# A change to a kernel

A Trainium2 kernel in raw Bass. Each change is traced through the code before it is run; then its result is given, and at the end why.

## The inputs

The reference program's inputs, by name, type and shape:

~~~text
L0_attn_x: float32 [8, 1024, 256]
L0_attn_norm_w: float32 [256]
L0_attn_in_proj_w: float32 [1288, 256]
L0_attn_conv_w: float32 [512, 4]
L0_attn_conv_b: float32 [512]
L0_attn_A_log: float32 [8]
L0_attn_D: float32 [8]
L0_attn_dt_bias: float32 [8]
L0_attn_out_proj_w: float32 [256, 512]
L0_ffn_in_proj_w: float32 [768, 256]
L0_ffn_in_proj_b: float32 [768]
L0_ffn_out_w: float32 [256, 256]
L0_ffn_out_b: float32 [256]
L0_ffn_ln1_g: float32 [256]
L0_ffn_ln1_b: float32 [256]
L0_ffn_router_w: float32 [8, 256]
L0_ffn_router_b: float32 [8]
L0_ffn_w1: float32 [8, 256, 256]
L0_ffn_b1: float32 [8, 256]
L0_ffn_w2: float32 [8, 256, 256]
L0_ffn_b2: float32 [8, 256]
L0_ffn_ln2_g: float32 [256]
L0_ffn_ln2_b: float32 [256]
~~~

## The kernel

This version passes the check below. Parts that the changes do not touch are left out, as marked.

~~~python
from contextlib import ExitStack
import concourse.bass as bass
from concourse import mybir
F32 = mybir.dt.float32
BF16 = mybir.dt.bfloat16
I32 = mybir.dt.int32
ALU = mybir.AluOpType
ACT = mybir.ActivationFunctionType
AX = mybir.AxisListType
P = 128
ROWS, SEQ, DM = 8, 1024, 256
KC = DM // P
DI = 512
XB = DI // P
NST = 128
HD = 64
NH = DI // HD
TAPS = 4
# ... lines 19 to 23 left out
EXP = 8
EPS = 1e-5
RMS_EPS = 1e-6
PROJ = 2 * DI + 2 * NST + NH
COL_X, COL_C, COL_B = DI, 2 * DI, 2 * DI + NST
WTOK = NST + NH
# ... lines 30 to 46 left out
        self.schedule, self.eng, self.first, self.last, self.u = schedule, eng, first, last, u
        self.held = {}
        self.steady = all(self.runs(lag) for lag in schedule.lags) and first > max(schedule.lags)
    def runs(self, lag):
        return lag <= self.first and self.last < lag + self.schedule.units
# ... lines 52 to 59 left out
    def now(self, lag, per=1, n=0):
        if self.last < lag:
            return 0
        if self.first >= lag + self.schedule.units:
            return per * self.schedule.units
        return self._hold((lag, per, per + n), lambda u: (u - lag + 1) * per + n, per * self.schedule.units)
    def prev(self, lag, per=1, n=0):
        if self.last < lag:
            return 0
        if self.first >= lag + self.schedule.units:
            return per * self.schedule.units
        return self._hold((lag, per, n), lambda u: (u - lag) * per + n, per * self.schedule.units)
MAIN = Schedule([0, 1, 2, 3, 7, 8, 9], UNITS)
A1, A2, A3, B1, B2, B3, B4 = MAIN.lags
MLP = Schedule([0, 1, 2, 3, 4, 5, 6], SORTED // 2)
C1, C2, C3, C4, C5, C6, C7 = MLP.lags
RING = 8
ROW = DM + 1
TOKENS = ROWS * SEQ
def bank_free(pe, p, latest, *earlier):
    for sem, count in (latest,) if p.steady else (latest,) + earlier:
        pe.wait_ge(sem, count)
def program(nc, a):
    with ExitStack() as ctx:
# ... lines 84 to 87 left out
        def sem(name):
            return ctx.enter_context(nc.semaphore(name))
        w_in = sb("w_in", [P, KC, PROJ])
        w_out = sb("w_out", [P, XB, DM])
        w_qkv = sb("w_qkv", [P, KC, 3 * DM])
        w_o = sb("w_o", [P, KC, DM])
# ... lines 94 to 106 left out
        ln2_g = sb("ln2_g", [P, DM])
        ln2_b = sb("ln2_b", [P, DM])
        ident = sb("ident", [P, P])
        upto = sb("upto", [P, P])
        before = sb("before", [P, P])
# ... lines 112 to 128 left out
        xnT = sb("xnT", [P, KC, 2, P])
# ... lines 130 to 135 left out
        cv = sb("cv", [P, XB, 2, P])
        xhT = sb("xhT", [P, XB, 2, P])
# ... lines 138 to 144 left out
        sz = sb("sz", [P, 2, DI])
        em = sb("em", [P, 2, NH, P])
        xh = sb("xh", [P, 2, DI])
# ... lines 148 to 154 left out
        x0 = sb("x0", [P, 2, DM])
        s1 = sb("s1", [P, 2, DM])
        st_c = sb("st_c", [P, 2, 6])
        mv_c = sb("mv_c", [P, 2, 2])
        var_c = sb("var_c", [P, 2])
        rs_c = sb("rs_c", [P, 2])
        x1 = sb("x1", [P, 2, DM])
# ... lines 162 to 168 left out
        xb = sb("xb", [P, 2, DM])
# ... lines 170 to 180 left out
        cxT = sb("cxT", [P, KC, 2, P])
        x1r = sb("x1r", [P, 2, DM])
        mrb = sb("mrb", [P, 2, 2])
        x0b = sb("x0b", [P, 2, DM])
# ... lines 185 to 205 left out
        idx = sb("idx", [P, 2 * RING], I32)
# ... lines 207 to 210 left out
        pX = ps("pX", [P, 2, 512])
        pY = ps("pY", [P, 2, 512])
        pZ = ps("pZ", [P, 2, 512])
# ... lines 214 to 221 left out
        LN = 5
        ln_a, xn_ok, xnT_ps, xnT_sb, cbT_ps, cbT_sb = (sem(n) for n in ("ln_a", "xn_ok", "xnT_ps", "xnT_sb", "cbT_ps", "cbT_sb"))
        tok_ps, btok_sb, soft, xs_ps, xs_sb = (sem(n) for n in ("tok_ps", "btok_sb", "soft", "xs_ps", "xs_sb"))
        SOFT = 3
        halo_in, halo_out, conv, xhT_ok = (sem(n) for n in ("halo_in", "halo_out", "conv", "xhT_ok"))
# ... lines 227 to 230 left out
        z_ps, sz_ok, arg_ps, exp_ok = (sem(n) for n in ("z_ps", "sz_ok", "arg_ps", "exp_ok"))
        xh_ps, xh_sb, dtx_ok, wdtx_ok, dx_ok, m_ok = (sem(n) for n in ("xh_ps", "xh_sb", "dtx_ok", "wdtx_ok", "dx_ok", "m_ok"))
        inter_ps, intra_ps, st_ps, hdec, h_ok = (sem(n) for n in ("inter_ps", "intra_ps", "st_ps", "hdec", "h_ok"))
        yin_ok, ysum_ok, yd_ok, y_ok = (sem(n) for n in ("yin_ok", "ysum_ok", "yd_ok", "y_ok"))
        yT_ps, yT_sb, out_ps, x0_ok, s1_ok, ln_c, s1n_ok, x1_ok = (sem(n) for n in ("yT_ps", "yT_sb", "out_ps", "x0_ok", "s1_ok", "ln_c", "s1n_ok", "x1_ok"))
        ln_b, kept_ok, xb_ok, xbT_ps, xbT_sb, qkv_ps, qkv_sb = (sem(n) for n in ("ln_b", "kept_ok", "xb_ok", "xbT_ps", "xbT_sb", "qkv_ps", "qkv_sb"))
        qk_ok, sc_ok, mx_ok, scm_ok, e_ok, den_ok, rden_ok = (sem(n) for n in ("qk_ok", "sc_ok", "mx_ok", "scm_ok", "e_ok", "den_ok", "rden_ok"))
        pr_ok, pv_ok, cx_ok = (sem(n) for n in ("pr_ok", "pv_ok", "cx_ok"))
        cxT_ps, cxT_sb, ao_ps, mrb_ok, x0b_ok, x0o_ok, s2_ok = (sem(n) for n in ("cxT_ps", "cxT_sb", "ao_ps", "mrb_ok", "x0b_ok", "x0o_ok", "s2_ok"))
        ln_f, s2n_ok, hg_ok, hb_ok = (sem(n) for n in ("ln_f", "s2n_ok", "hg_ok", "hb_ok"))
        hT_ps, hT_sb, lg_ps, lg_sb = (sem(n) for n in ("hT_ps", "hT_sb", "lg_ps", "lg_sb"))
        route, onehot_ok, routed, r_exp, r_ps, idx_ok = (sem(n) for n in ("route", "onehot_ok", "routed", "r_exp", "r_ps", "idx_ok"))
        hs_in = [sem(f"hs_in{j}") for j in range(2)]
        scattered = [sem(f"scattered{j}") for j in range(2)]
        ha_in, h2_in, haT_ps, haT_sb, f1_ps, g_ok, gT_ps, gT_sb, f2_ps = (
            sem(n) for n in ("ha_in", "h2_in", "haT_ps", "haT_sb", "f1_ps", "g_ok", "gT_ps", "gT_sb", "f2_ps"))
        s3_ok, ln_g, s3n_ok, l2g_ok, l2b_ok, ln_h, y_fin = (
            sem(n) for n in ("s3_ok", "ln_g", "s3n_ok", "l2g_ok", "l2b_ok", "ln_h", "y_fin"))
        whose_ok, gathered, sum_ok, idx2_ok, idx3_ok, filled, out_sent = (
            sem(n) for n in ("whose_ok", "gathered", "sum_ok", "idx2_ok", "idx3_ok", "filled", "out_sent"))
        x_v = a["x"].rearrange("b (c p) d -> c p b d", p=P)
        x1_v = a["x1_d"][0:TOKENS, :].rearrange("(b c p) d -> c p b d", b=ROWS, p=P)
        h_v = a["h_d"].rearrange("(v r p) d -> v p r d", r=2, p=P)
        h_n = a["h_d"].rearrange("(n p) d -> p n d", p=P)
        sorted_n = a["sorted_d"].rearrange("(n p) d -> p n d", p=P)
        sorted_rows = a["sorted_d"].rearrange("(v r p) d -> v p r d", r=2, p=P)
        sorted_v = a["sorted_d"][:, 0:DM].rearrange("(v r p) d -> v p r d", r=2, p=P)
        def at(view, i):
            if isinstance(i, int):
                return view[i]
            return view[bass.ds(i, 1)].rearrange("o p r d -> (o p) r d")
        def x_unit(view, v):
# ... lines 263 to 266 left out
            return view[bass.ds(chunk, 1), :, bass.ds((v & 3) * 2, 2), :].rearrange("o p r d -> (o p) r d")
        def rows_of(v):
            return slice(2 * (v % PAIRS), 2 * (v % PAIRS) + 2) if isinstance(v, int) else bass.ds((v & 3) * 2, 2)
        def row_of(v, r):
            return slice(2 * (v % PAIRS) + r, 2 * (v % PAIRS) + r + 1) if isinstance(v, int) else bass.ds((v & 3) * 2 + r, 1)
        def slot_of(v, r):
            return slice(2 * (v % 8) + r, 2 * (v % 8) + r + 1) if isinstance(v, int) else bass.ds((v & 7) * 2 + r, 1)
        def group_of(v):
            return slice(ROWS * (v // 4 % 2), ROWS * (v // 4 % 2) + ROWS) if isinstance(v, int) else bass.ds(((v >> 2) & 1) * ROWS, ROWS)
        def unit_slice(v, n=1):
            return slice(v * n, v * n + n) if isinstance(v, int) else bass.ds(v * n, n)
# ... lines 278 to 280 left out
        def waits_apart(eng, *waits):
            for s, c in waits:
                eng.wait_ge(s, c)
            c = held_column.setdefault(tuple(w[0].name for w in waits), len(held_column))
            if eng.engine == mybir.EngineType.Pool:
                nc.gpsimd.tensor_tensor(pool_held[:, c:c + 1], half[:, 0:1], half[:, 0:1], ALU.mult)
            else:
                nc.vector.memset(dve_held[:, c:c + 1], 0.0)
        block = ctx.enter_context(nc.Block())
        @block.sync
        def _(sp):
# ... lines 292 to 298 left out
            sp.dma_start(w_in[:], a["w_in"]).then_inc(w_in_in, 16)
# ... lines 300 to 302 left out
            def body(p):
# ... lines 304 to 313 left out
                if p.runs(A3):
                    sp.wait_ge(x1_ok, p.now(A3))
                    sp.dma_start(x_unit(x1_v, p.unit(A3)), x1[:]).then_inc(x1_out, 16)
# ... lines 317 to 330 left out
            with sp.Fori(1, TILES // (2 * RING)) as i:
                for j in range(2):
                    sp.wait_ge(scattered[j], i * (16 * RING))
                    sp.dma_start(ring[:, RING * j:RING * (j + 1), 0:DM], h_n[:, bass.ds((2 * i + j) * RING, RING), :]).then_inc(hs_in[j], 16)
            for j in range(2):
                sp.wait_ge(scattered[j], 16 * (TILES // 2))
            def mlp(p):
# ... lines 338 to 340 left out
                if p.runs(C4):
                    sp.wait_ge(s3_ok, p.prev(C4))
                    sp.wait_ge(whose_ok, p.prev(C4))
                    sp.dma_start(xr_row[:], at(sorted_rows, p.unit(C4))).then_inc(h2_in, 16)
# ... lines 345 to 347 left out
        def _(pe):
            def transposes(out, src, cols):
                for c in range(cols):
                    for r in range(2):
                        mm = nc.tensor.transpose(out[:, c, r, :], src[:, r, c * P:(c + 1) * P], ident[:])
# ... lines 353 to 355 left out
            def project(out, lhs, weights, kn, start_col, cols):
                for k in range(kn):
                    mm = nc.tensor.matmul(out, lhs(k), weights[:, k, start_col:start_col + cols],
                                          start=(k == 0), stop=(k == kn - 1))
                return mm
            pe.wait_ge(consts, 1)
            pe.wait_ge(prep, 1)
            def args(p, r):
                for half_ in range(2):
                    nc.tensor.matmul(pY[:, half_, :], ident_h[:], future[:].unsqueeze(1).to_broadcast([P, 4, P]),
                                     start=True, stop=False, skip_group_check=True)
                    for i in range(4):
                        hd = 4 * half_ + i
                        mm = nc.tensor.matmul(pY[:, half_, i * P:(i + 1) * P], da[:, r, hd:hd + 1].to_broadcast([P, P]),
                                              upto[:], start=False, stop=(i == 3), skip_group_check=True)
                return mm
            def inter(p, r, out):
                return nc.tensor.matmul(out, cb[:, 0, r, :], state[:, row_of(p.unit(A2), r), :], start=True, stop=True)
            def intra(r, out):
                for hd in range(NH):
                    mm = nc.tensor.matmul(out[:, hd * HD:(hd + 1) * HD], em[:, r, hd, :],
                                          dtx[:, r, hd * HD:(hd + 1) * HD], start=True, stop=True)
                return mm
            def new_state(r, out):
                return nc.tensor.matmul(out, cb[:, 1, r, :], wdtx[:, r, :], start=True, stop=True)
            def body(p):
                if p.first == A3:
                    pe.wait_ge(w_in_2, 64)
                    pe.wait_ge(prep, 2)
                if p.runs(A2):
                    pe.wait_ge(da_ok, p.now(A2))
                    bank_free(pe, p, (yin_ok, p.prev(A2, 2)), (bc_sb, p.prev(A1)))
# ... lines 388 to 397 stand in the diff
                    transposes(pY[:, 0, :].rearrange("p (c r t) -> p c r t", c=2, r=2), cx, KC).then_inc(cxT_ps, 1)
                if p.runs(B4):
                    pe.wait_ge(hb_ok, p.now(B4))
# ... lines 401 to 406 stand in the diff
                if p.runs(A3):
                    pe.wait_ge(y_ok, p.now(A3))
                    bank_free(pe, p, (h_ok, p.prev(A2, 2)), (ysum_ok, p.prev(A2, 2)), (s2_ok, p.prev(B3)), (soft, p.prev(A1, SOFT)),
                              (btok_sb, p.prev(A1)), (s1_ok, p.prev(A3)))
                    if p.steady:
                        pe.wait_ge(ysum_ok, p.prev(A2, 2))
                    transposes(yT_v, y, XB).then_inc(yT_ps, 1)
                if p.runs(B4):
                    pe.wait_ge(hT_sb, p.now(B4))
                    for r in range(2):
                        mm = project(pW[:, r * EXP:(r + 1) * EXP], lambda k: hT[:, k, r, :], w_r, KC, 0, EXP)
                    mm.then_inc(lg_ps, 1)
                if p.runs(A2):
                    pe.wait_ge(xhT_ok, p.now(A2))
                    pe.wait_ge(sz_ok, p.now(A2))
                    for r in range(2):
                        for b in range(XB):
                            mm = nc.tensor.transpose(pX[:, r, b * P:(b + 1) * P], xhT[:, b, r, :], ident[:])
                    mm.then_inc(xh_ps, 1)
                if p.runs(A3):
                    pe.wait_ge(yT_sb, p.now(A3))
# ... lines 428 to 439 stand in the diff
                    transposes(pY[:, 1, :].rearrange("p (c r t) -> p c r t", c=2, r=2), xn, KC).then_inc(xnT_ps, 1)
                if p.runs(B1):
# ... lines 442 to 447 stand in the diff
                    for r in range(2):
                        mm = project(pZ[:, 0, r * WTOK:(r + 1) * WTOK], lambda k: xnT[:, k, r, :], w_in, KC, COL_B, WTOK)
                    mm.then_inc(tok_ps, 1)
                if p.runs(A2):
                    bank_free(pe, p, (xbT_sb, p.now(B1)), (xnT_sb, p.now(A1)), (exp_ok, p.prev(A2, 2, 1)))
                    args(p, 1).then_inc(arg_ps, 1)
                if p.runs(A1):
                    bank_free(pe, p, (lg_sb, p.now(B4)), (yin_ok, p.prev(A2, 2)), (cbT_sb, p.prev(A1)))
                    for m in range(2):
                        for k in range(KC):
                            mm = nc.tensor.matmul(pWt[:, m, :, :], w_in[:, k, COL_C + m * NST:COL_C + (m + 1) * NST],
                                                  xnT[:, k, :, :], start=(k == 0), stop=(k == KC - 1))
                    mm.then_inc(cbT_ps, 1)
                    bank_free(pe, p, (xh_sb, p.now(A2)), (qkv_sb, p.prev(B1, 2)), (xs_sb, p.prev(A1)))
                    for b in range(XB):
                        for k in range(KC):
                            mm = nc.tensor.matmul(xT_v[:, b, :, :], w_in[:, k, COL_X + b * P:COL_X + (b + 1) * P],
                                                  xnT[:, k, :, :], start=(k == 0), stop=(k == KC - 1))
                    mm.then_inc(xs_ps, 1)
                if p.runs(A1):
                    pe.wait_ge(cbT_sb, p.now(A1))
                    bank_free(pe, p, (decay, p.now(A2, DECAY)), (yin_ok, p.prev(A2, 2)), (bc_sb, p.prev(A1)))
                    for r in range(2):
                        mm = nc.tensor.matmul(pV[:, r * P:(r + 1) * P], cb_new[:, 1, r, :], cb_new[:, 0, r, :], start=True, stop=True)
                    mm.then_inc(bc_ps, 1)
                if p.runs(A2):
                    pe.wait_ge(h_ok, p.prev(A2, 2))
# ... lines 475 to 481 left out
                    intra(0, pZ[:, 0, :]).then_inc(intra_ps, 1)
                if p.runs(B1):
                    bank_free(pe, p, (exp_ok, p.now(A2, 2)), (xnT_sb, p.now(A1)), (cxT_sb, p.now(B3)), (qkv_sb, p.prev(B1, 2)))
                    pe.wait_ge(xbT_sb, p.now(B1))
                    project(pY[:, 0, :], lambda k: xbT[:, k, 0, :], w_qkv, KC, 0, 2 * DM)
                    project(pY[:, 1, 0:DM], lambda k: xbT[:, k, 0, :], w_qkv, KC, 2 * DM, DM).then_inc(qkv_ps, 1)
                if p.runs(A2):
                    pe.wait_ge(wdtx_ok, p.now(A2))
                    bank_free(pe, p, (s2_ok, p.now(B3)), (yT_sb, p.now(A3)), (h_ok, p.prev(A2, 2)))
                    new_state(0, pZ[:, 1, :]).then_inc(st_ps, 1)
# ... lines 492 to 495 left out
                    intra(1, pZ[:, 0, :]).then_inc(intra_ps, 1)
                    pe.wait_ge(h_ok, p.prev(A2, 2, 1))
                    new_state(1, pZ[:, 1, :]).then_inc(st_ps, 1)
                if p.runs(B1):
                    bank_free(pe, p, (xs_sb, p.now(A1)), (xh_sb, p.now(A2)), (qkv_sb, p.prev(B1, 2)))
                    project(pX[:, 0, :], lambda k: xbT[:, k, 1, :], w_qkv, KC, 0, 2 * DM)
                    project(pX[:, 1, 0:DM], lambda k: xbT[:, k, 1, :], w_qkv, KC, 2 * DM, DM).then_inc(qkv_ps, 1)
            MAIN.run(pe, body)
            pe.wait_ge(onehot_ok, 1)
            pe.wait_ge(qkv_sb, 2 * UNITS)
            onehot = part(5)
            nc.tensor.matmul(pX[:, 0, :], before[:], onehot, start=True, stop=True)
            nc.tensor.matmul(pX[:, 1, :], ones[:], onehot, start=True, stop=True).then_inc(r_ps, 1)
# ... lines 509 to 516 left out
            def mlp(p):
                if p.runs(C4):
                    pe.wait_ge(gT_sb, p.now(C4))
                    pe.wait_ge(s3_ok, p.prev(C4))
                    for r in range(2):
                        mm = layer(pY[:, 0, r * DM:(r + 1) * DM], cxT, r, w2, b2, expert_of(p, C4, r))
                    mm.then_inc(f2_ps, 1)
                if p.runs(C2):
                    pe.wait_ge(haT_sb, p.now(C2))
                    pe.wait_ge(g_ok, p.prev(C2))
                    for r in range(2):
                        mm = layer(pX[:, 0, r * DM:(r + 1) * DM], xnT, r, w1, b1, expert_of(p, C2, r))
                    mm.then_inc(f1_ps, 1)
                if p.runs(C1):
                    pe.wait_ge(ha_in, p.prev(C1, 16, 16))
                    pe.wait_ge(haT_sb, p.prev(C1))
                    transposes(pWt, xa, KC).then_inc(haT_ps, 1)
                if p.runs(C3):
                    pe.wait_ge(g_ok, p.now(C3))
                    pe.wait_ge(gT_sb, p.prev(C3))
                    transposes(pVt, cx, KC).then_inc(gT_ps, 1)
            MLP.run(pe, mlp)
        @block.scalar
        def _(act):
            copy = nc.scalar.copy
# ... lines 542 to 552 left out
                for r in range(2):
                    ins = nc.scalar.activation(out[:, r, :], x[:, r, :], ACT.Identity, bias=shift[:, r:r + 1], scale=factor[:, r:r + 1])
                return ins
            def body(p):
                if p.runs(A3):
                    act.wait_ge(xr_in, p.prev(A3, 16, 16))
# ... lines 559 to 568 stand in the diff
                    copy(cxT[:], pY[:, 0, :].rearrange(t4, c=2, r=2)).then_inc(cxT_sb, 1)
                if p.runs(B4):
                    act.wait_ge(hT_ps, p.now(B4))
# ... lines 572 to 577 stand in the diff
                    act.wait_ge(yin_ok, p.prev(A2, 2))
                    nc.scalar.activation(ex[:], sm[:], ACT.Exp).then_inc(ex_ok, 1)
                if p.runs(A2):
                    decays(p, 0).then_inc(exp_ok, 1)
                if p.runs(A3):
# ... lines 583 to 592 stand in the diff
                    norm_rows(xn, xa, nm_a[:, 1, :], rs_a[:, 1, :]).then_inc(xn_ok, 1)
                if p.runs(B1):
# ... lines 595 to 600 stand in the diff
                    act.wait_ge(s2_ok, p.prev(B3))
                    norm_rows(x0b, x1r, mrb[:, 0, :], mrb[:, 1, :]).then_inc(x0b_ok, 1)
                if p.runs(B2):
                    act.wait_ge(scm_ok, p.now(B2))
                    act.wait_ge(pv_ok, p.prev(B2, 2))
                    nc.scalar.activation(pr[:], sc[:], ACT.Exp).then_inc(e_ok, 1)
                if p.runs(A1):
                    act.wait_ge(xnT_ps, p.now(A1))
                    act.wait_ge(xs_ps, p.prev(A1))
                    act.wait_ge(z_ps, p.now(A2))
                    copy(xnT[:], pY[:, 1, :].rearrange(t4, c=2, r=2)).then_inc(xnT_sb, 1)
                if p.runs(B1):
                    act.wait_ge(xbT_ps, p.now(B1))
                    act.wait_ge(qkv_ps, p.prev(B1, 2))
                    copy(xbT[:], pY[:, 0, :].rearrange(t4, c=2, r=2)).then_inc(xbT_sb, 1)
                if p.runs(A1):
                    act.wait_ge(tok_ps, p.now(A1))
                    act.wait_ge(shift_ok, p.now(A2))
                    copy(cb_new[:, 2, :, :], pZ[:, 0, 0:2 * WTOK].rearrange("p (r w) -> p r w", r=2)[:, :, 0:NST]).then_inc(btok_sb, 1)
                if p.runs(A2):
                    decays(p, 1).then_inc(exp_ok, 1)
                if p.runs(A1):
                    act.wait_ge(cbT_ps, p.now(A1))
                    copy(cb_new[:, 0:2, :, :], pW[:, :].rearrange(t4, c=2, r=2)).then_inc(cbT_sb, 1)
                    act.wait_ge(soft, p.prev(A1, SOFT, 1))
                    nc.scalar.activation(dt_e[:], dt_in[:], ACT.Exp).then_inc(soft, 1)
                if p.runs(A3):
                    act.wait_ge(ln_c, p.now(A3, LN))
                    norm_rows(s1, s1, nm_c, rs_c).then_inc(s1n_ok, 1)
                if p.runs(A1):
                    act.wait_ge(bc_ps, p.now(A1))
                    act.wait_ge(m_ok, p.now(A2, 2))
                    copy(bc[:], pV[:, 0:2 * P].rearrange("p (r t) -> p r t", r=2)).then_inc(bc_sb, 1)
# ... lines 634 to 640 stand in the diff
                    ins.then_inc(conv, 1)
                    copy(xs[:, :, :, TAPS - 1:], xT_v).then_inc(xs_sb, 1)
                if p.runs(B3):
                    act.wait_ge(ln_f, p.now(B3, LN))
                    norm_rows(s2, s2, nm_f, rs_f).then_inc(s2n_ok, 1)
                if p.runs(A1):
                    act.wait_ge(soft, p.prev(A1, SOFT, 2))
# ... lines 648 to 656 stand in the diff
            def mlp(p):
                if p.runs(C5):
                    act.wait_ge(ln_g, p.now(C5, LN))
                    act.wait_ge(l2g_ok, p.prev(C5))
                    norm_rows(s1, s2, nm_c, rs_c).then_inc(s3n_ok, 1)
                if p.runs(C6):
                    act.wait_ge(ln_h, p.now(C6, LN))
                    act.wait_ge(sum_ok, p.now(C7, 2))
                    norm_rows(x1, h, nm_f, rs_f).then_inc(y_fin, 1)
                if p.runs(C1):
                    act.wait_ge(haT_ps, p.now(C1))
                    act.wait_ge(f1_ps, p.now(C2))
                    copy(xnT[:], pW[:, :].rearrange(t4, c=2, r=2)).then_inc(haT_sb, 1)
                if p.runs(C3):
                    act.wait_ge(gT_ps, p.now(C3))
                    act.wait_ge(f2_ps, p.now(C4))
                    copy(cxT[:], pV[:, :].rearrange(t4, c=2, r=2)).then_inc(gT_sb, 1)
                if p.runs(C2):
                    act.wait_ge(f1_ps, p.now(C2))
                    act.wait_ge(gT_ps, p.now(C3))
                    nc.scalar.activation(cx[:].rearrange("p r d -> p (r d)"), pX[:, 0, :], ACT.Gelu).then_inc(g_ok, 1)
            MLP.run(act, mlp)
        @block.vector
        def _(dve):
            v = nc.vector
            def norm_stats(sem, base, x, st, mv, var):
# ... lines 683 to 685 left out
                waits_apart(dve, (sem, base(1)))
# ... lines 687 to 690 left out
                if var is not None:
                    v.tensor_scalar(var[:, 0:2], mv[:, :, 1], EPS, None, ALU.add).then_inc(sem, 1)
                else:
                    v.tensor_scalar(var_a[:, 0, :], mv[:, :, 1], EPS, None, ALU.add)
                    v.tensor_scalar(var_a[:, 1, :], mv[:, :, 1], 1.0 + RMS_EPS, EPS * RMS_EPS, ALU.mult, ALU.add).then_inc(sem, 1)
            def norm_shift(sem, count, out, mean, factor):
                dve.wait_ge(sem, count)
                v.scalar_tensor_tensor(out, mean, -1.0, factor, ALU.mult, ALU.mult).then_inc(sem, 1)
# ... lines 699 to 704 left out
            v.tensor_scalar(neg_a[:], neg_a[:], -1.0, None, ALU.mult).then_inc(route, 1)
# ... lines 706 to 711 left out
            def products(p, r):
                dve.wait_ge(qkv_sb, p.prev(B1, 2))
                dve.wait_ge(cx_ok, p.prev(B2, 2))
                v.tensor_tensor(prod[:, r, :, :], qkv[:, group_of(p.unit(B2)), DM:2 * DM],
                                qkv[:, slot_of(p.unit(B2), r), 0:DM].to_broadcast([P, ROWS, DM]), ALU.mult).then_inc(qk_ok, 1)
            def sums(p, r):
                dve.wait_ge(qk_ok, p.prev(B2, 2, r + 1))
                dve.wait_ge(e_ok, p.prev(B2))
                v.tensor_reduce(sc[:, r, :, :].rearrange("p s h -> p (s h)"), prod[:, r, :, :].rearrange("p s (h d) -> p (s h) d", d=AD),
                                AX.X, ALU.add).then_inc(sc_ok, 1)
            def context(p, r):
                dve.wait_ge(pv_ok, p.prev(B2, 2, r + 1))
                dve.wait_ge(cxT_ps, p.now(B3))
                v.tensor_reduce(cx[:, r, :], prod[:, r, :, :].rearrange("p s c -> p c s"), AX.X, ALU.add).then_inc(cx_ok, 1)
# ... lines 726 to 750 left out
            def body(p):
# ... lines 752 to 869 left out
                if p.first == A1:
# ... lines 871 to 873 left out
                    v.tensor_scalar(qkv_b[:, 0:DM], qkv_b[:, 0:DM], AD ** -0.5, None, ALU.mult).then_inc(prep, 1)
# ... lines 875 to 913 left out
            for e in range(EXP):
                ins = v.tensor_tensor_scan(incl3[:, e, :], tot.rearrange(te, e=EXP)[:, :, e], zero[:, 0:TILES], 0.0, ALU.add, ALU.add)
            then(ins)
            then(v.tensor_tensor(rank.rearrange(te, e=EXP), incl.rearrange("p (e t) -> p t e", e=EXP), tot.rearrange(te, e=EXP), ALU.subtract))
            then(v.tensor_tensor(rank, pX[:, 0, :], rank, ALU.add))
            then(v.tensor_copy(re[:, 0, :], incl3[:, :, TILES - 1]))
            cmp3 = part(4).rearrange("p (e t) -> p e t", e=EXP)
            then(v.tensor_tensor(cmp3, re[:, 0, :].unsqueeze(2).to_broadcast([P, EXP, TILES]),
                                 count_f[:, 0:TILES].unsqueeze(1).to_broadcast([P, EXP, TILES]), ALU.is_gt))
            then(v.tensor_reduce(re[:, 1, :], cmp3, AX.X, ALU.add))
            then(v.tensor_tensor_scan(re[:, 2, :], re[:, 1, :], zero[:, 0:EXP], 0.0, ALU.add, ALU.add))
            then(v.tensor_tensor(re[:, 3, :], re[:, 2, :], re[:, 1, :], ALU.subtract))
            then(v.tensor_scalar(re[:, 3, :], re[:, 3, :], float(P), None, ALU.mult))
            then(v.tensor_tensor(rank.rearrange(te, e=EXP), rank.rearrange(te, e=EXP), re[:, 3, :].unsqueeze(1).to_broadcast([P, TILES, EXP]), ALU.add))
            then(v.tensor_tensor(rank, rank, oneh, ALU.mult))
            then(v.tensor_reduce(rt[:, 0, :], rank.rearrange(te, e=EXP), AX.X, ALU.add))
            then(v.tensor_copy(dest_i[:], rt[:, 0, :]))
            then(v.tensor_scalar(re[:, 2, :], re[:, 2, :], float(P), None, ALU.mult))
            cmps = part(6, SORTED * EXP).rearrange(te, e=EXP)
            then(v.tensor_tensor(cmps, count_f[:].unsqueeze(2).to_broadcast([P, SORTED, EXP]),
                                 re[:, 2, :].unsqueeze(1).to_broadcast([P, SORTED, EXP]), ALU.is_ge))
            expert_f = part(4, SORTED)
            then(v.tensor_reduce(expert_f, cmps, AX.X, ALU.add))
            then(v.tensor_scalar(expert_f, expert_f, float(EXP - 1), None, ALU.min))
# ... lines 938 to 952 stand in the diff
                    dve.wait_ge(s3n_ok, p.now(C5))
# ... lines 954 to 969 stand in the diff
            MLP.run(dve, mlp)
        @block.gpsimd
        def _(pool):
            g = nc.gpsimd
            steps = [0]
# ... lines 975 to 1004 left out
            def power(sem, count, out, in_):
                pool.wait_ge(sem, count)
                g.tensor_tensor(out, in_, half[:, 0:2] if len(in_.shape) == 2 else half[:].rearrange("p (a r) -> p a r", a=2),
                                ALU.pow).then_inc(sem, 1)
# ... lines 1009 to 1011 left out
            def body(p):
                if 0 < p.first <= FILLS:
                    tiles = slice((p.first - 1) * SORTED // FILLS, p.first * SORTED // FILLS)
                    pool.dma_start(sorted_n[:, tiles, :], zero[:].unsqueeze(1).to_broadcast([P, SORTED // FILLS, ROW])).then_inc(filled, 16)
                if p.first == 0:
                    pool.dma_start(a["x1_d"][TOKENS:TOKENS + P, :], zero[:, 0:DM]).then_inc(filled, 16)
                if p.runs(A2):
                    waits_apart(pool, (cbT_sb, p.now(A2)), (btok_sb, p.now(A2)), (inter_ps, p.prev(A2, 2)), (st_ps, p.prev(A2, 2)))
# ... lines 1020 to 1022 left out
                if p.runs(A1):
                    power(ln_a, p.prev(A1, LN, 3), rs_a, var_a[:])
                    waits_apart(pool, (conv, p.prev(A1, TAPS)), (halo_out, p.prev(A1)))
                    g.tensor_copy(xs[:, :, :, 0:TAPS - 1].rearrange("p b r k -> p r b k"), halo[:, rows_of(p.unit(A1)), :, :]).then_inc(halo_in, 1)
                if p.runs(A2):
                    pool.wait_ge(xh_sb, p.now(A2))
# ... lines 1029 to 1041 left out
                if p.runs(B3):
                    pool.wait_ge(x0b_ok, p.now(B3))
                    g.tensor_tensor(x0b[:], x0b[:], o_b[:].unsqueeze(1).to_broadcast([P, 2, DM]), ALU.add).then_inc(x0o_ok, 1)
                if p.runs(A3):
                    power(ln_c, p.prev(A3, LN, 3), rs_c[:], var_c[:])
                def weighted(r):
                    g.tensor_tensor(prod[:, r, :, :].rearrange("p s (h d) -> p s h d", d=AD),
                                    qkv[:, group_of(p.unit(B2)), 2 * DM:3 * DM].rearrange("p s (h d) -> p s h d", d=AD),
                                    pr[:, r, :, :].unsqueeze(3).to_broadcast([P, ROWS, AH, AD]), ALU.mult).then_inc(pv_ok, 1)
# ... lines 1051 to 1057 left out
                if p.runs(A2):
                    for r in range(2):
                        pool.wait_ge(inter_ps, p.prev(A2, 2, r + 1))
                        st = state[:, row_of(p.unit(A2), r), :].rearrange("p o (h d) -> p (o h) d", h=NH)
                        g.tensor_tensor(st, st, ex[:, 2, r, :].unsqueeze(2).to_broadcast([P, NH, HD]), ALU.mult).then_inc(hdec, 1)
                if p.runs(A1):
                    waits_apart(pool, (xs_sb, p.now(A1)), (halo_in, p.now(A1)))
                    g.tensor_copy(halo[:, rows_of(p.unit(A1)), :, :], xs[:, :, :, P:P + TAPS - 1].rearrange("p b r k -> p r b k")).then_inc(halo_out, 1)
                if p.runs(B3):
# ... lines 1067 to 1069 left out
                    g.tensor_tensor(h[:], s2[:], ln1_g[:].unsqueeze(1).to_broadcast([P, 2, DM]), ALU.mult).then_inc(hg_ok, 1)
                    pool.wait_ge(hg_ok, p.now(B3))
                    g.tensor_tensor(h[:], h[:], ln1_b[:].unsqueeze(1).to_broadcast([P, 2, DM]), ALU.add).then_inc(hb_ok, 1)
                if p.runs(A2):
                    pool.wait_ge(ysum_ok, p.now(A2, 2))
                    pool.wait_ge(dx_ok, p.now(A2))
                    pool.wait_ge(sz_ok, p.now(A2))
                    g.tensor_tensor(y[:], y[:], xh[:], ALU.add).then_inc(yd_ok, 1)
                    pool.wait_ge(yd_ok, p.now(A2))
                    g.tensor_tensor(y[:], y[:], sz[:], ALU.mult).then_inc(y_ok, 1)
            MAIN.run(pool, body)
            pool.wait_ge(routed, 1)
            pool.wait_ge(filled, 16 * (FILLS + 1))
            def scatter(i):
                for j in range(2):
                    if not isinstance(i, int):
                        waits_apart(pool, (scattered[j], i * (16 * RING)))
                    tiles = bass.ds((2 * i + j) * RING, RING) if not isinstance(i, int) else slice(j * RING, (j + 1) * RING)
                    g.tensor_copy(idx[:, j * RING:(j + 1) * RING], dest_i[:, tiles]).then_inc(idx_ok, 1)
                    g.tensor_copy(ring[:, j * RING:(j + 1) * RING, DM], token_f[:, tiles]).then_inc(idx_ok, 1)
                    waits_apart(pool, (idx_ok, i * 4 + j * 2 + 2), (hs_in[j], i * 16 + 16))
                    for q in range(j * RING, (j + 1) * RING):
                        g.indirect_dma_start(a["sorted_d"], bass.IndirectOffsetOnAxis(idx[:, q:q + 1], 0), ring[:, q, :], None).then_inc(scattered[j], 16)
            scatter(0)
            with pool.Fori(1, TILES // (2 * RING)) as i:
                scatter(i)
            for j in range(2):
                pool.wait_ge(scattered[j], 16 * (TILES // 2))
            def send(r):
                g.indirect_dma_start(a["out"], bass.IndirectOffsetOnAxis(idx[:, 2 + r:3 + r], 0), xb[:, r, :], None).then_inc(out_sent, 16)
            def fetch(r):
                g.indirect_dma_start(x0b[:, r, :], None, a["x1_d"], bass.IndirectOffsetOnAxis(idx[:, r:r + 1], 0)).then_inc(gathered, 16)
            def mlp(p):
                def number(r):
                    g.tensor_copy(idx[:, 2 + r:3 + r], whose[:, one(p.unit(C7) * 2 + r)]).then_inc(idx2_ok, 1)
                if p.runs(C4):
                    waits_apart(pool, (h2_in, p.prev(C4, 16, 16)))
                    g.tensor_copy(whose[:, unit_slice(p.unit(C4), 2)], xr_row[:, :, DM]).then_inc(whose_ok, 1)
                if p.runs(C7):
                    if p.first > C7:
                        waits_apart(pool, (out_sent, p.prev(C7, 32, -16)))
                    number(0)
                    waits_apart(pool, (idx2_ok, p.prev(C7, 2, 1)), (sum_ok, p.prev(C7, 2, 1)), (out_sent, p.prev(C7, 32)))
# ... lines 1113 to 1129 stand in the diff
            pool.wait_ge(out_sent, 16 * SORTED)
def kernel(**inputs):
    import numpy as np
    import concourse.bacc as bacc
    from concourse.bass_utils import run_bass_kernel_spmd
# ... lines 1135 to 1139 left out
    state_b, state_c = wt[:, 2 * DI:2 * DI + NST], wt[:, 2 * DI + NST:2 * DI + 2 * NST]
    arrays = {
        "x": g["a_x"],
        "w_in": blocks(np.concatenate([wt[:, :2 * DI], state_c, state_b, wt[:, 2 * DI + 2 * NST:]], axis=1)),
        "w_out": blocks(g["a_out_proj_w"].T),
        "w_qkv": blocks(g["f_in_proj_w"].T),
        "w_o": blocks(g["f_out_w"].T),
# ... lines 1147 to 1150 left out
        "norm_w": g["a_norm_w"].reshape(KC, P).T, "conv_w": np.moveaxis(g["a_conv_w"].reshape(XB, P, TAPS), 1, 0),
# ... lines 1152 to 1166 left out
~~~

## The check

Each version is built for the chip and then run in the instruction-level simulator with its race detector on. The run must end, and the outputs must be finite and agree with the reference within bounds. A version can fail by a data race, a semaphore race, a deadlock, NaN or inf, wrong values, a read of memory that it has not written, or a refusal by the build. The simulator fills memory that was never written with NaN and refuses most reads of bytes that still belong to an earlier tile.

## Change 1, to the kernel above

~~~diff
--- before.py
+++ after.py
@@ -388,10 +388,6 @@
                     rhs = da[:, :, :].rearrange("p r h -> p (r h)")
                     nc.tensor.matmul(pV[:, 0:16], upto[:], rhs, start=True, stop=True)
                     nc.tensor.matmul(pV[:, 16:32], ones[:], rhs, start=True, stop=True).then_inc(cum_ps, 1)
-                    bank_free(pe, p, (qkv_sb, p.prev(B1, 2)), (xs_sb, p.prev(A1)), (xh_sb, p.prev(A2)))
-                    for r in range(2):
-                        mm = project(pX[:, r, :], lambda k: xnT[:, k, r, :], w_in, KC, 0, DI)
-                    mm.then_inc(z_ps, 1)
                 if p.runs(B3):
                     pe.wait_ge(cx_ok, p.now(B3, 2))
                     bank_free(pe, p, (qkv_sb, p.prev(B1, 2)), (exp_ok, p.prev(A2, 2)), (xbT_sb, p.prev(B1)), (cxT_sb, p.prev(B3)))
@@ -401,6 +397,10 @@
                     bank_free(pe, p, (yin_ok, p.prev(A2, 2)), (cbT_sb, p.prev(A1)), (lg_sb, p.prev(B4)))
                     transposes(pWt, h, KC).then_inc(hT_ps, 1)
                 if p.runs(A2):
+                    bank_free(pe, p, (qkv_sb, p.prev(B1, 2)), (xs_sb, p.prev(A1)), (xh_sb, p.prev(A2)))
+                    for r in range(2):
+                        mm = project(pX[:, r, :], lambda k: xnT[:, k, r, :], w_in, KC, 0, DI)
+                    mm.then_inc(z_ps, 1)
                     bank_free(pe, p, (cxT_sb, p.now(B3)), (xnT_sb, p.prev(A1)), (xbT_sb, p.prev(B1)), (qkv_sb, p.prev(B1, 2)),
                               (exp_ok, p.prev(A2, 2)))
                     args(p, 0).then_inc(arg_ps, 1)
@@ -428,12 +428,6 @@
                     for r in range(2):
                         mm = project(pZ[:, 0, r * DM:(r + 1) * DM], lambda k: yT[:, k, r, :], w_out, XB, 0, DM)
                     mm.then_inc(out_ps, 1)
-                if p.runs(B3):
-                    pe.wait_ge(cxT_sb, p.now(B3))
-                    bank_free(pe, p, (yT_sb, p.now(A3)), (h_ok, p.prev(A2, 2)), (s2_ok, p.prev(B3)))
-                    for r in range(2):
-                        mm = project(pZ[:, 1, r * DM:(r + 1) * DM], lambda k: cxT[:, k, r, :], w_o, KC, 0, DM)
-                    mm.then_inc(ao_ps, 1)
                 if p.runs(A1):
                     pe.wait_ge(xn_ok, p.now(A1))
                     bank_free(pe, p, (exp_ok, p.prev(A2, 2, 1)), (qkv_sb, p.prev(B1, 2)), (xnT_sb, p.prev(A1)))
@@ -442,6 +436,12 @@
                     pe.wait_ge(xb_ok, p.now(B1))
                     bank_free(pe, p, (exp_ok, p.prev(A2, 2, 1)), (cxT_sb, p.now(B3)), (qkv_sb, p.prev(B1, 2)), (xbT_sb, p.prev(B1)))
                     transposes(pY[:, 0, :].rearrange("p (c r t) -> p c r t", c=2, r=2), xb, KC).then_inc(xbT_ps, 1)
+                if p.runs(B3):
+                    pe.wait_ge(cxT_sb, p.now(B3))
+                    bank_free(pe, p, (yT_sb, p.now(A3)), (h_ok, p.prev(A2, 2)), (s2_ok, p.prev(B3)))
+                    for r in range(2):
+                        mm = project(pZ[:, 1, r * DM:(r + 1) * DM], lambda k: cxT[:, k, r, :], w_o, KC, 0, DM)
+                    mm.then_inc(ao_ps, 1)
                 if p.runs(A1):
                     pe.wait_ge(xnT_sb, p.now(A1))
                     bank_free(pe, p, (s1_ok, p.now(A3)), (ysum_ok, p.prev(A2, 2)), (soft, p.prev(A1, SOFT)), (btok_sb, p.prev(A1)))
@@ -559,10 +559,6 @@
                     act.wait_ge(s1_ok, p.prev(A3))
                     act.wait_ge(mr_ok, p.now(A3))
                     norm_rows(x0, xr, mr[:, 0, :], mr[:, 1, :]).then_inc(x0_ok, 1)
-                if p.runs(A2):
-                    act.wait_ge(z_ps, p.now(A2))
-                    act.wait_ge(y_ok, p.prev(A2))
-                    nc.scalar.activation(sz[:], pX[:], ACT.Silu).then_inc(sz_ok, 1)
                 if p.runs(B3):
                     act.wait_ge(cxT_ps, p.now(B3))
                     act.wait_ge(ao_ps, p.prev(B3))
@@ -572,6 +568,12 @@
                     act.wait_ge(lg_ps, p.prev(B4))
                     copy(hT[:], pW[:, :].rearrange(t4, c=2, r=2)).then_inc(hT_sb, 1)
                 if p.runs(A2):
+                    act.wait_ge(conv, p.now(A2, TAPS))
+                    act.wait_ge(xh_ps, p.prev(A2))
+                    nc.scalar.activation(xhT[:], cv[:], ACT.Silu).then_inc(xhT_ok, 1)
+                    act.wait_ge(z_ps, p.now(A2))
+                    act.wait_ge(y_ok, p.prev(A2))
+                    nc.scalar.activation(sz[:], pX[:], ACT.Silu).then_inc(sz_ok, 1)
                     act.wait_ge(decay, p.now(A2, DECAY))
                     act.wait_ge(wdtx_ok, p.prev(A2))
                     act.wait_ge(hdec, p.prev(A2, 2))
@@ -583,10 +585,6 @@
                     act.wait_ge(yT_ps, p.now(A3))
                     act.wait_ge(out_ps, p.prev(A3))
                     copy(yT[:], yT_v).then_inc(yT_sb, 1)
-                if p.runs(A2):
-                    act.wait_ge(xh_ps, p.now(A2))
-                    act.wait_ge(yd_ok, p.prev(A2))
-                    copy(xh[:], pX[:]).then_inc(xh_sb, 1)
                 if p.runs(A1):
                     act.wait_ge(ln_a, p.now(A1, LN))
                     act.wait_ge(xnT_ps, p.prev(A1))
@@ -595,6 +593,10 @@
                     act.wait_ge(ln_b, p.now(B1, LN))
                     act.wait_ge(xbT_ps, p.prev(B1))
                     norm_rows(xb, x1, nm_b, rs_b).then_inc(xb_ok, 1)
+                if p.runs(A2):
+                    act.wait_ge(xh_ps, p.now(A2))
+                    act.wait_ge(yd_ok, p.prev(A2))
+                    copy(xh[:], pX[:]).then_inc(xh_sb, 1)
                 if p.runs(B3):
                     act.wait_ge(mrb_ok, p.now(B3))
                     act.wait_ge(x1r_in, p.prev(B3, 16, 16))
@@ -634,7 +636,7 @@
                     act.wait_ge(xs_ps, p.now(A1))
                     act.wait_ge(conv, p.prev(A1, TAPS))
                     act.wait_ge(halo_out, p.prev(A1))
-                    act.wait_ge(xhT_ok, p.prev(A1))
+                    act.wait_ge(xhT_ok, p.now(A2))
                     for b in range(XB):
                         ins = nc.scalar.activation(cv[:, b, :, :], xT_v[:, b, :, :], ACT.Identity,
                                                    bias=conv_b[:, b:b + 1], scale=conv_w[:, b, TAPS - 1:TAPS])
@@ -648,9 +650,6 @@
                     act.wait_ge(dtx_ok, p.now(A2))
                     act.wait_ge(da_ok, p.prev(A1))
                     nc.scalar.activation(dt[:], dt_e[:], ACT.Ln, bias=1.0).then_inc(soft, 1)
-                    act.wait_ge(conv, p.now(A1, TAPS))
-                    act.wait_ge(xh_ps, p.now(A2))
-                    nc.scalar.activation(xhT[:], cv[:], ACT.Silu).then_inc(xhT_ok, 1)
             MAIN.run(act, body)
             act.wait_ge(r_exp, 1)
             nc.scalar.activation(part(0), part(0), ACT.Exp).then_inc(r_exp, 1)
@@ -938,15 +937,16 @@
             v.tensor_copy(expert_i[:], expert_f).then_inc(routed, 1)
             dve.wait_ge(routed, 1)
             def mlp(p):
+                def residual(r):
+                    dve.wait_ge(gathered, p.prev(C7, 32, 16 * r + 16))
+                    dve.wait_ge(y_fin, p.now(C7))
+                    if p.first > C7:
+                        dve.wait_ge(out_sent, p.prev(C7, 32, 16 * (r - 1)))
+                    v.tensor_tensor(xb[:, r, :], x1[:, r, :], x0b[:, r, :], ALU.add).then_inc(sum_ok, 1)
+                if p.runs(C7):
+                    residual(0)
                 if p.runs(C5):
                     norm_shift(ln_g, p.now(C5, LN, -1), nm_c[:], mv_c[:, :, 0], rs_c[:])
-                if p.runs(C7):
-                    dve.wait_ge(gathered, p.now(C7, 32))
-                    dve.wait_ge(y_fin, p.now(C7))
-                    for r in range(2):
-                        if p.first > C7:
-                            dve.wait_ge(out_sent, p.prev(C7, 32, 16 * (r - 1)))
-                        v.tensor_tensor(xb[:, r, :], x1[:, r, :], x0b[:, r, :], ALU.add).then_inc(sum_ok, 1)
                 if p.runs(C4):
                     dve.wait_ge(h2_in, p.prev(C4, 16, 16))
                     dve.wait_ge(f2_ps, p.now(C4))
@@ -954,16 +954,18 @@
                     v.tensor_tensor(s2[:], pY[:, 0, :].rearrange("p (r d) -> p r d", r=2), xr[:], ALU.add).then_inc(s3_ok, 1)
                 if p.runs(C6):
                     norm_shift(ln_h, p.now(C6, LN, -1), nm_f[:], mv_f[:, :, 0], rs_f[:])
+                if p.runs(C7):
+                    residual(1)
                 if p.runs(C4):
                     dve.wait_ge(s3_ok, p.now(C4))
                     norm_stats(ln_g, lambda n: p.prev(C4, LN, n), s2, st_c, mv_c, var_c)
                 if p.runs(C5):
                     dve.wait_ge(s3n_ok, p.now(C5))
-                    dve.wait_ge(y_fin, p.now(C6))
-                    v.tensor_tensor(h[:], s1[:], ln2_g[:].unsqueeze(1).to_broadcast([P, 2, DM]), ALU.mult).then_inc(l2g_ok, 1)
+                    v.tensor_tensor(x0[:], s1[:], ln2_g[:].unsqueeze(1).to_broadcast([P, 2, DM]), ALU.mult).then_inc(l2g_ok, 1)
                 if p.runs(C5):
                     dve.wait_ge(l2g_ok, p.now(C5))
-                    v.tensor_tensor(h[:], h[:], ln2_b[:].unsqueeze(1).to_broadcast([P, 2, DM]), ALU.add).then_inc(l2b_ok, 1)
+                    dve.wait_ge(y_fin, p.now(C6))
+                    v.tensor_tensor(h[:], x0[:], ln2_b[:].unsqueeze(1).to_broadcast([P, 2, DM]), ALU.add).then_inc(l2b_ok, 1)
                 if p.runs(C5):
                     dve.wait_ge(l2b_ok, p.now(C5))
                     norm_stats(ln_h, lambda n: p.prev(C5, LN, n), h, st_f, mv_f, var_f)
@@ -1113,17 +1115,18 @@
                     send(0)
                     number(1)
                 if p.runs(C6):
-                    waits_apart(pool, (gathered, p.prev(C6, 32)), (sum_ok, p.now(C7, 2)), (whose_ok, p.now(C6)))
+                    waits_apart(pool, (gathered, p.prev(C6, 32)), (sum_ok, p.prev(C7, 2, 1)), (whose_ok, p.now(C6)))
                     g.tensor_copy(idx[:, 0:2], whose[:, unit_slice(p.unit(C6), 2)]).then_inc(idx3_ok, 1)
                     waits_apart(pool, (idx3_ok, p.now(C6)))
                     fetch(0)
-                if p.runs(C4):
-                    power(ln_g, p.prev(C4, LN, 3), rs_c[:], var_c[:])
                 if p.runs(C7):
                     waits_apart(pool, (out_sent, p.prev(C7, 32, 16)), (idx2_ok, p.now(C7, 2)), (sum_ok, p.now(C7, 2)))
                     send(1)
                 if p.runs(C6):
+                    waits_apart(pool, (sum_ok, p.now(C7, 2)))
                     fetch(1)
+                if p.runs(C4):
+                    power(ln_g, p.prev(C4, LN, 3), rs_c[:], var_c[:])
                 if p.runs(C5):
                     power(ln_h, p.prev(C5, LN, 3), rs_f[:], var_f[:])
             MLP.run(pool, mlp)
~~~

### Trace

1. The diff, hunk by hunk.
 - PE: the z projection (reads `xnT`, writes both `pX` banks, `z_ps`) moves behind the cxT and hT transposes.
 - PE: the `ao_ps` projection (`pZ[:, 1]`) moves behind the xnT and xbT transposes.
 - ACT: `sz` moves behind the `cxT` and `hT` copies. `xhT` moves from the end of A1 to A2. The `xh` copy moves behind the `xn` and `xb` norms. The `cv` write waits `xhT_ok` `now(A2)`.
 - DVE mlp: the sum into `xb` becomes `residual(0)` and `residual(1)`, with new counts on `gathered`. The `ln2_g` product goes to `x0`, and the `y_fin` wait moves to the bias add.
 - Pool mlp: `fetch(0)` needs only `sum_ok` `prev(C7, 2, 1)`, `fetch(1)` waits `sum_ok` `now(C7, 2)`, and `power(ln_g, ...)` moves behind `fetch(1)`.

2. Counts of the moved xhT. With A1 = 0 and A2 = 1, at body u the wait `conv, p.now(A2, TAPS)` is 4u, which the previous body's convolution reaches. `xh_ps, p.prev(A2)` is u-1, so the PE has read the old `xhT`. The `cv` write waits `xhT_ok` at `now(A2)` = u, reached earlier in the same ACT body. At u = 0 it is 0. At u = UNITS, A2 still runs and gives the last xhT. Total increments stay UNITS. The PE's `xhT_ok, p.now(A2)` is u as well, so this closes.

3. Does z still find its inputs and its bank? `xnT` is overwritten by ACT only after `act.wait_ge(z_ps, p.now(A2))`, which remains. `pX` is guarded by `(qkv_sb, p.prev(B1, 2))`, moved along with z. The xh transposes still wait `sz_ok`. The cycle question: ACT copies `cxT` and `hT` before it waits for `z_ps`, and the PE issues the transposes for both before z. Their inputs `cx_ok` `now(B3, 2)` and `hb_ok` `now(B4)` belong to units finished one body earlier. No cycle is seen.

4. Banks without the old waits. In steady bodies `bank_free` waits only for its first pair. The cxT transposes wait `qkv_sb` themselves. `args(p, 0)` waits `cxT_sb` `now(B3)`, so the xbT transposes into `pY[:, 0]` are ordered after the cxT copy even though the ao block, which also waited on it, now comes later. The ao output in `pZ[:, 1]` waits `yT_sb` and precedes `new_state`, which waits `s2_ok` `now(B3)`. The bank ordering holds.

5. Can ao behind `xn_ok` and `xb_ok` deadlock? The DVE consumer of `ao_ps` is among left-out lines. If it also takes `x0b` (as `x0o_ok` suggests), that `x0b` comes from an ACT norm already behind `xn` and `xb` in the passing order, so no new cycle arises. For the `xh` copy behind both norms, a cycle through `ln_a` or `ln_b` would need DVE or Pool to wait for `xh_sb`, or for something that depends on it, before supplying them. Pool's `ln_a` power is printed before its `xh_sb` wait. The DVE order and the `ln_b` power are left out, and no fault follows from the printed lines.

6. DVE `x0` in mlp. The bias add waits `l2g_ok` `now(C5)` before reading `x0`. `norm_stats` waits `l2b_ok` before the next product can write `x0`. Main-phase use of `x0` lies behind the main pipeline. `h` is written only after `y_fin` `now(C6)`, so ACT's read of the old `h` is finished. The bytes are written before they are read.

7. Pool and DVE around `fetch(0)`. C6 = 5, C7 = 6. In body 6 `fetch(0)` for unit 1 overwrites `x0b[:, 0, :]` after `sum_ok` ≥ 2·0+1 = 1, which is `residual(0)` of unit 0. `fetch(1)` waits `sum_ok` ≥ 2, which is `residual(1)`. The write-after-read pairs close. Row `idx[:, 0:2]` is rewritten only after `gathered, p.prev(C6, 32)`, all earlier gathers landed.

8. Outgoing sends. `send(1)` waits `out_sent` ≥ 32v+16 before it is issued, so `send(0)` has completed. `residual(0)` waits 32v-16 and `residual(1)` waits 32v, each met by a unique set of completed sends because every send is preceded by a wait for the one before. `send(0)` of the next unit follows `out_sent, p.prev(C7, 32)`. These partial counts are sound.

9. Incoming gathers, tested the same way. `residual(r)` has `dve.wait_ge(gathered, p.prev(C7, 32, 16 * r + 16))`. For unit 0, body 6, `residual(0)` waits for 16 and `residual(1)` for 32. The old code waited only for `now(C7, 32)` = 32, the total of both. Does anything hold `fetch(1)` until `fetch(0)` has added its 16? In body 5 Pool waits `gathered` ≥ 0, `sum_ok` ≥ 0 and `whose_ok` ≥ 2 (C4 = 3, `now(C6)` is 1, so ≥ 1), copies the indices, waits `idx3_ok` ≥ 1 and issues `fetch(0)`. C7 does not run. Then comes `waits_apart(pool, (sum_ok, p.now(C7, 2)))`, which is 0, and `fetch(1)` is issued. Both add 16 to `gathered`, and no wait on `gathered` stands between them.

10. Correction to step 9: `whose_ok` is waited at 1 only; the result is unaffected. In a middle body, say u = 20, unit 15 is fetched. Before `fetch(0)` stands `gathered` ≥ 480. Between the fetches stand `out_sent` ≥ 464 and `sum_ok` ≥ 30. `residual(1)` of unit 14 gives that sum after `gathered` ≥ 480, which concerns older fetches. So `fetch(0)` (480 to 496) and `fetch(1)` (to 512) can still be in flight together, and body 21 waits for 496.

11. What the wait at +16 means. The Trainium skill's page "DMA: Bandwidth & Descriptors" says that a DMA's increments come from up to 16 engines finishing independently, that two DMAs in flight on one semaphore can fill each other's count, and that the same queue does not order completions. With 10 increments of `fetch(0)` and 6 of `fetch(1)`, `residual(0)` passes while parts of `x0b[:, 0, :]` have not landed. The last wait per unit, +32, is a full total and sound.

12. Weighing. The main-loop moves close on the printed lines, with a residual deadlock possibility only in left-out order. The intermediate `gathered` count is ambiguous for every MLP unit from body 6 on, regardless of timing, because two unordered DMAs can meet it. The stale read of `x0b[:, 0, :]` is its consequence. The forecast is a semaphore race on `gathered`.

Verdict before the run: it fails with a semaphore race (chance of passing: 6 in 100).

### Result

The version failed with a semaphore race.

~~~text
SemaphoreRace: DVE (I-6693) waits for semaphore $223 gathered >= 16, which can be met by Pool (I-7869) (incremented it to 16) and also by Pool (I-7874) (incremented it to 32): on hardware the wait may pass after either.
~~~

## Trying a fix

Steps 9 to 11 found this: `gathered` >= 16 is the wait of `residual(0)`, I-7869 is `fetch(0)`, I-7874 is `fetch(1)`. The repair must order the second gather's increment after the first's; a wait before `fetch(1)` does so without another semaphore.

~~~diff
--- before.py
+++ after.py
@@ -1124,5 +1124,5 @@
                     send(1)
                 if p.runs(C6):
-                    waits_apart(pool, (sum_ok, p.now(C7, 2)))
+                    waits_apart(pool, (sum_ok, p.now(C7, 2)), (gathered, p.prev(C6, 32, 16)))
                     fetch(1)
                 if p.runs(C4):
~~~

For unit v, `fetch(1)` is issued only after `gathered` reaches 32v+16, which only `fetch(0)` can supply, and the next `fetch(0)` already waits for the full 32v+32. Both waits of `residual` then have one meaning. The new wait depends on a gather already issued, so it adds no cycle. The hold column merely changes its key. One more held count on Pool, whose storage is left out, and a hidden second fault remain as risks. Chance of passing: 86 in 100.

The patched version passed the check.

The run confirms that ordering `fetch(1)` behind the landing of `fetch(0)` clears the race and that Pool's extra held count builds; the patched version was not run on a chip. The patch cures the fault but adds more order than the data needs: it gives up having both gathers in flight, and both `power` calls now stand behind that wait. The early `residual(0)` stays. The "must" before the patch is too strong: with a semaphore for each gather, each wait of `residual` would also have one meaning while both gathers are in flight.

## Why change 1 failed

The rule comes from the Trainium skill's page "DMA: Bandwidth & Descriptors": a count short of the total, on one semaphore shared by two DMAs in flight, does not say which has landed. For two such DMAs, an increment that a wait did not count is safe only when it is ordered after that wait or after the increments counted.

The original kernel waited for `p.now(C7, 32)`, the total of both gathers, before either sum.

On a chip: increments from 16 engines of both DMAs can add to 16 while part of `x0b[:, 0, :]` is stale (not run).

The trace in hindsight. The forecast was right. Steps 9 to 11 decided it. Step 9 says "`whose_ok` ≥ 2"; `p.now(C6)` at body 5 is (5 - 5 + 1) = 1, as the same sentence ends and step 10 corrects. The values for u = 20 (480, 464, 30, 496, 512) recount correctly. Steps 2, 3, 5 and 6 rest partly on left-out DVE or Pool lines. The patched version keeps the main-loop moves, the `x0` product and the partial `out_sent` counts, so the check raised no fault there, which answers step 5's deadlock doubt as far as the check goes.

To carry over. When one wait for the total of two DMAs is split into a wait per DMA, give each DMA its own semaphore, or check that nothing lets the second be in flight before the first has landed; otherwise the intermediate count on a shared semaphore identifies neither.
